# A change to a kernel

A Trainium2 kernel in Tile. Each change is traced through the code before it is run; then its result is given, and at the end why.

## The inputs

From the reference program:

~~~python
kernel_name = 'mk_xattn_seq_d1_seqx_r4_2f29ba'
~~~

The reference program's inputs, by name, type and shape:

~~~text
x: float32 [8, 256, 512]
ctx_2048: float32 [8, 256, 512]
L0_xattn_ln1_w: float32 [512]
L0_xattn_ln1_b: float32 [512]
L0_xattn_ln2_w: float32 [512]
L0_xattn_ln2_b: float32 [512]
L0_xattn_maa_x: float32 [512]
L0_xattn_maa_w1: float32 [512, 160]
L0_xattn_maa_w2: float32 [5, 32, 512]
L0_xattn_maa_stack: float32 [5, 512]
L0_xattn_time_decay: float32 [512]
L0_xattn_decay_w1: float32 [512, 64]
L0_xattn_decay_w2: float32 [64, 512]
L0_xattn_faaaa: float32 [32, 16]
L0_xattn_Wr: float32 [512, 512]
L0_xattn_Wk: float32 [512, 512]
L0_xattn_Wv: float32 [512, 512]
L0_xattn_Wg: float32 [512, 512]
L0_xattn_Wo: float32 [512, 512]
L0_xattn_gn_w: float32 [512]
L0_xattn_gn_b: float32 [512]
L0_xattn_ffn_maa_k: float32 [512]
L0_xattn_ffn_maa_r: float32 [512]
L0_xattn_ffn_Wk: float32 [512, 512]
L0_xattn_ffn_Wr: float32 [512, 512]
L0_xattn_ffn_Wv: float32 [512, 512]
~~~

## The kernel

This version passes the check below.

~~~python
import heapq
from contextlib import ExitStack
import concourse.bass as bass
import concourse.tile as tile
from concourse import mybir
from concourse._compat import with_exitstack
F32 = mybir.dt.float32
AF = mybir.ActivationFunctionType
ALU = mybir.AluOpType
P = 128
NB, T, E = 8, 256, 512
H, S = 32, 16
NK = E // P
NQ = NK // 2
HT = T // 2
NT = T // P
HB = P // S
MAA, DEC = 32, 64
EPS = 1e-5
VECS = ["ln1_w", "ln1_b", "ln2_w", "ln2_b", "maa_x", "maa_0", "maa_1", "maa_2", "maa_3", "maa_4",
        "time_decay", "faaaa", "gn_w", "gn_b", "ffn_maa_k", "ffn_maa_r"]
NVEC = len(VECS)
C_HM, C_MEAN = 0, 32
C_SUM = C_MEAN + 32
C_SEL = C_SUM + P
NCONST = P + C_SEL + 2 * P
class Buf:
    def __init__(self, pool, name, view=lambda t: t):
        self.pool, self.name, self.place, self.left, self.view = pool, name, None, 0, view
        self.writers, self.readers, self.until = [], [], 0.0
        self.before = set()
    def __call__(self):
        return self.view(self.place)
class Part:
    def __init__(self, buf, view):
        self.buf, self.view = buf, view
    def __call__(self):
        return self.view(self.buf())
class Op:
    def __init__(self, engine, us, outs, ins, emit, mode):
        self.engine, self.us, self.emit, self.mode = engine, us, emit, mode
        self.bufs = list(dict.fromkeys([*outs, *ins]))
        self.before, self.after, self.waits = [], [], 0
        self.ready = self.start = self.end = 0.0
        self.number, self.kind = 0, engine + "".join(c for c in self.bufs[0].name if not c.isdigit())
class Plan:
    LATENCY = {"PE": 0.3, "DVE": 0.18, "ACT": 0.16, "POOL": 0.12, "DMA": 0.8}
    SWITCH = {"ACT": 1.3, "PE": 0.1}
    GAP = {"PE": 0.03, "DVE": 0.16, "ACT": 0.04, "POOL": 0.11, "DMA": 0.03}
    def __init__(self):
        self.stages, self.pools, self.bufs = [[]], {}, {}
    def pool(self, name, tiles):
        self.pools[name] = [[0.0, t] for t in tiles]
        self.bufs[name] = []
    def fixed(self, t, name):
        b = Buf(None, name)
        b.place = t
        return b
    def add(self, engine, us, outs, ins, emit, mode=None, into=(), lag=0.0, kb=0, part=False):
        outs, ins, into = ([getattr(b, "buf", b) for b in bs] for bs in (outs, ins, into))
        op = Op(engine, us, outs, ins, emit, mode)
        op.lag, op.wire = self.LATENCY[engine] + lag, kb / 245
        op.bufs += [b for b in into if b not in op.bufs]
        edges = set()
        for b in ins:
            edges.update(b.writers)
            b.readers.append(op)
        for b in outs:
            if not part or b.readers or not b.writers or b.writers[0].engine != engine:
                b.before = {*b.writers, *b.readers}
                b.writers, b.readers = [], []
            edges.update(b.before)
            b.writers.append(op)
        for o in edges - {op}:
            op.before.append(o)
            o.after.append(op)
        self.stages[-1].append(op)
    def stage(self):
        self.stages.append([])
        return len(self.stages) - 2
    TURNS = """
        389 659 273 446 513 525 531 621 752 397 431 577 766 828 794 350 679 580 374 359 441 560 170 210 628 546 540 180
        612 129 607 212 489,
        134 440 253 326 135 258 501 113 114 417 222 376 493 473 336 224 49 284 83 136 127 499 44 448 495 426 480 568 365
        159 435 100 694 407 467 443 506 574 806 451 561 391 660 579 295 655 757 353 554 401 274 562 742 770 657 593 743
        802 732 800 285 521 156 550 1 997 619 3 721 288 322 823 849 46 707 784 644 842 817 576 908 439 764 239 787 1005
        1013 677 459 971 338 674 981 2 1050 809 378 1028 975 705,
        206 216 194 502 600 112 176 640 143 71 741 512 138 520 698 255 715 315 298 52 124 722 110 920 724 843 924 635 24
        760 737 801 1019 334 492 54 479 903 345 845 988 0 1004 361 642 664 297 591 822 595 780 645 1056 19 87 687 1044
        1082 811 388 601 1024 1085 929 42 1080 893 1003 1054 319 511 692 360 832 609 1053 105 494 726 390 582 703 1171
        839 1012 1198 30 484 1124 946 4 1157 1127 139 1227 773 712 1257 187 236,
        254 771 131 229 434 116 789 215 158 728 227 923 683 980 408 1067 653 945 291 989 497 1129 589 744 1131 634 851
        1222 331 1081 1051 257 1239 1037 1240 761 412 596 1043 427 1201 559 430 983 1184 976 837 1059 835 398 1086 243
        1336 987 35 681 565 848 1345 581 58 305 1279 474 119 1342 927 691 1309 670 1093 471 948 1378 421 1275 301 786
        469 706 902 1186 1346 1141 1394 1375 649 982 1403 491 678 1361 1119 571 1431 1088 1233 1496 1322 1509,
        256 1383 1450 1461 1473 527 1216 868 504 1498 1487 673 1491 665 676 232 548 1180 697 557 699 1520 507 1419 1514
        1373 1208 1423 1535 615 1061 1344 1551 944 1393 1384 366 1482 1300 1308 1555 1281 1567 648 1164 1576 1148 1583
        1330 1182 1653 1132 585 592 1221 543 539 1658 538 1268 308 1173 1594 1006 1695 1563 1079 1439 1690 1446 1415
        1664 1207 1499 1553 1543 1162 1203 1459 1152 1202 1197 1703 1711 682 1735 1777 1413 1706 1760 197 1719 1768 186
        1785 1175 1603 1814 1622 1605,
        269 1699 702 1715 1725 220 149 954 1674 1704 1723 1779 1781 304 1627 1619 1797 312 163 286 617 1799 1310 1639
        311 1422 1749 1820 1828 536 384 235 1857 1771 1645 1646 1629 1635 1644 1630 1826 126 1835 1436 1618 1864 1325
        1609 1598 1469 1673 1248 1951 189 1527 175 656 1956 1967 1825 40 1832 1902 1647 74 1895 1759 1844 1860 1637 1640
        1642 1636 1638 1770 1893 921 1556 1591 999 1724 95 1920 1269 1650 1949 1964 203 1968 1971 339 1933 1666 1433
        2013 2041 211 2020 1963 2033,
        352 1791 1841 1809 994 1710 1144 1614 1813 1945 1958 1978 463 1167 445 418 1970 541 169 372 405 1998 1158 1306
        2026 510 455 522 551 2049 1776 1083 2061 778 2085 1432 1559 2069 1185 2132 949 1391 2053 1508 1091 1341 1974
        1990 1000 1048 1549 1493 2130 1112 1883 964 957 2156 2042 2183 2067 1174 2120 2139 1060 1160 1272 2092 2154 1580
        2158 482 1206 2167 1329 684 544 2021 1335 1246 1115 1801 2155 1606 93 2218 588 2228 1163 2145 2176 2086 2193
        1009 2244 1866 1114 2233 1877 1065,
        382 2037 622 2161 368 668 960 1092 1542 2142 1095 2199 293 2083 710 753 1100 2192 1528 869 47 1155 1531 1226
        2220 461 1898 1676 1631 2231 2115 1632 2235 729 1665 2082 590 909 894 767 2169 1550 1634 1988 1991 2007 1633
        2200 993 528 1999 1589 2291 420 2294 782 1960 120 2303 320 2330 500 2260 996 2270 2252 1094 1453 2271 671 2178
        2077 1472 1713 1020 2246 476 458 1105 772 316 1977 2278 1657 43 2281 1677 2297 2292 1327 386 2293 2304 1358 2336
        208 2080 2345 1199 1063,
        910 2203 2063 2202 97 2217 1774 144 39 2284 2301 260 2312 283 940 1026 519 1721 1166 643 553 1838 1737 1150 2309
        1950 1928 2331 1922 2334 1930 1936 2054 2058 2196 1859 1925 2055 348 1939 2059 1985 2340 790 1688 1021 1089 1442
        358 1178 1463 1462 2366 109 1953 2369 1757 791 2375 922 2408 1069 2352 1819 150 2351 1379 1852 2355 1145 1142
        1975 1684 1427 2390 2353 530 1104 1410 680 1177 252 2365 1464 1465 2389 2325 130 2381 250 962 2379 503 48 629
        564 2413 2174 1810 2440,
        545 911 866 217 8 1030 905 906 27 272 204 23 26 213 369 873 880 768 867 485 884 891 1018 863 177 762 874 876 750
        450 878 882 990 14 1055 690 1027 688 972 188 356 961 815 1034 549 32 266 793 1029 223 597 84 720 992 912 425 534
        1130 185 259 183 268 1078 792 1074 351 347 810 157 1057 889 179 263 862 1084 349 623 669 805 1113 65 516 193
        1219 779 1179 1140 875 984 456 885 1120 877 385 883 1007 1033 1107 276 146 460 1154 1161 886 470 919 1230 552,
        498 61 1223 556 608 1274 399 393 1402 899 701 1181 31 1225 76 803 415 419 1031 56 807 542 1217 1133 1243 410 672
        1278 90 1251 1294 63 1324 1102 1355 1360 1354 103 1249 64 154 111 816 1349 610 1314 647 1252 1352 363 566 1292
        1193 1287 34 28 36 1416 570 1126 1256 1365 1370 403 1374 1388 1437 496 25 1362 535 1409 171 72 1371 620 1414
        1194 271 1366 953 1454 380 1480 517 1440 1039 1289 1483 1501 783 666 1380 1468 1478 1328 731 1411 1486 1497 69
        1070 1417 1488 1503 1511 1087 1387,
        808 1474 1506 1457 890 184 1538 357 1671 1401 148 709 1392 1510 558 354 1404 422 1529 449 943 1405 804 1539 748
        1512 178 1532 524 675 633 604 1530 641 1565 830 1536 967 1544 101 1258 41 1297 1566 1218 1585 730 1303 1564 1015
        1607 344 759 1537 1123 1613 855 1686 244 248 986 1575 1655 1315 1582 1623 1121 1602 1135 1626 12 15 16 1363 1656
        1429 1700 714 1518 1685 1714 1722 1369 1773 1485 1755 1441 1732 769 1716 1560 1691 1739 1767 1593 624 1661 1730
        238 240 1780 1675 1599 1727 1502 1772 1800 625,
        632 1541 1775 575 928 1807 689 125 1040 518 935 1698 746 1784 950 1264 1265 442 1802 1428 1787 1110 1156 1118
        466 1390 1562 931 1601 81 1762 777 1746 686 1831 938 1816 1769 1808 942 859 1669 578 242 1625 1856 328 1764 1804
        181 870 196 1678 1793 1397 1573 1736 1886 939 1935 1806 1865 1843 1448 1868 362 1914 78 1318 1916 1693 1277 1795
        1242 1833 651 1901 11 1425 1837 1796 1915 1745 1954 1966 1913 1892 1941 1641 1923 404 33 1884 1927 1271 1931
        1726 1946 505 371 1904 1590 1899 1940 1400 1071 1981 605,
        1032 1906 974 1350 1911 1997 55 602 569 59 998 646 192 1592 532 1959 1066 1718 1733 1621 2001 1888 1889 2032 844
        2000 1624 1058 2012 1495 1995 930 1778 1926 2009 1986 2031 1729 2008 916 2046 631 1817 2047 1600 53 1262 1284
        2014 925 1744 2045 1753 2029 1134 775 2076 2101 1319 1654 1430 2073 2072 1869 2068 233 265 2087 2094 1188 1190
        1189 1447 1870 2057 1728 2091 1973 2096 1146 515 1803 1449 2136 333 2089 2050 2110 1313 2151 2162 1890 2113 2170
        245 1451 2109 858 850 2175 1649 2108 1101 2168 1874 1984 2195 2198,
        1424 2181 736 529 452 2213 214 475 2261 483 1232 329 2171 21 104 847 661 45 2090 1337 2184 1153 1192 1196 1595
        2205 1386 75 2221 1952 2204 1948 2022 658 1570 2226 2224 487 1011 1805 2209 719 2190 2206 937 2227 2146 1689
        2207 152 1707 1708 2191 2219 1546 2234 2241 2266 392 1842 437 2237 2250 1972 2248 2249 1993 2262 2275 2245 1316
        1994 704 1241 2259 2188 429 951 141 2240 453 20 2258 2287 1854 2256 2265 1754 2289 162 1187 29 2269 2286 234
        1139 2267 1408 2285 1298 2131 1010 2238 164 2298 788 2313 472,
        1195 2302 13 526 914 2323 37 400 887 829 813 833 262 337 1740 2257 209 321 2315 2018 2310 1261 1301 555 2030
        2307 1266 1149 1295 1170 1752 1238 1320 2135 2333 1017 1861 1568 1395 115 2239 1302 834 1368 2279 2337 1460 2295
        2321 1260 2230 1545 2194 2320 1321 1323 1282 2350 959 2378 2308 2329 836 1738 2332 606 2343 1209 841 2335 1588
        2341 2367 375 2346 201 1137 428 2114 2344 735 464 1515 1829 161 2357 2363 2296 2372 142 1610 2359 1717 2276 2373
        1608 2354 739 2290 2124 1989 2360 2361 237 2371 1900 2382 1500,
        1579 2376 2066 2383 73 2306 2395 205 2441 654 2173 1697 2374 2384 1957 2386 2399 160 2017 1929 2377 1001 118
        2392 1979 2388 1125 2406 1680 1932 2380 207 335 2398 2419 2436 2412 2144 2410 1147 2314 1687 2034 2409 468 2422
        2280 637 1812 1062 228 1023 2040 2416 1850 2426 2127 2254 2460 1848 1072 2404 2431 2402 2429 2349 2438 1490 2439
        1581 195 913 1151 2443 172 508 509 795 2423 2411 2437 477 1212 2453 147 2433 1682 2415 2137 2447 1052 2448 241
        2454 1456 457 2180 2427 2452 1896 901 2456 17 2462 907 630 895 756,
        62 846 1270 717 50 785 153 190 700 1267 364 1312 1293 1376 713 838 1143 616 219 755 1211 1250 140 174 432 1348
        1377 965 327 941 936 1364 1452 454 221 1455 979 1244 933 1304 1276 603 955 1466 563 537 1484 970 478 952 317 424
        1204 1245 1326 1340 1096 1097 1382 1259 38 1494 1098 1311 667 840 1504 1255 1516 1467 1507 1288 1522 122 1526
        860 416 1521 343 267 947 958 1548 1389 342 1540 1213 1022 1237 1253 1572 1475 1615 1099 1305 1554 1470 1561 1412
        438,
        261 1533 827 900 66 968 1002 1234 1372 1247 1547 973 966 1584 1068 892 1652 977 1492 765 367 1399 67 1534 86
        1597 1651 1008 1016 1339 1420 1557 1692 1014 225 1702 1667 1169 198 1228 346 230 776 1628 102 411 108 1444 1731
        1077 77 310 294 1756 275 281 282 1611 1766 1734 1333 1331 1751 1586 1571 1406 1789 926 231 1705 1792 1696 89 594
        1761 1231 613 292 355 465 1285 1477 1786 1840 1168 1818 1476 1471 1748 1701 1858 1758 1742 1919 246 1834 1839
        716 1921 1882,
        251 85 1822 1525 218 151 747 1620 799 861 854 1672 734 1876 1458 313 1885 1359 723 879 693 1254 373 533 586 1871
        978 309 1879 1782 1750 898 1907 1917 1036 1910 1918 1042 1660 145 1668 1741 1887 166 98 1338 614 1903 1937 57
        287 758 956 1942 413 462 444 1357 1955 1398 1612 1962 1552 92 1862 1845 1982 2005 433 1648 2004 2015 852 2060
        2025 991 1894 1980 904 1038 1811 1849 2044 814 2056 1891 2043 2052 1947 1878 1847 1574 1224 2121 377 2065 727
        2104 1317 2138,
        1111 598 1996 1617 60 2071 1505 2016 1694 725 599 1519 2028 2035 2074 325 1827 1853 1821 1347 481 718 341 173
        1159 2038 296 289 1851 2075 2062 2002 2107 1897 2003 1908 2105 915 1046 2079 1558 1396 2119 1049 1418 249 1191
        774 2152 1513 1117 1385 2010 2148 22 1523 324 387 2039 2027 2159 2164 395 685 2123 2102 18 2186 96 247 1172 2189
        394 1183 2122 2177 1578 2165 414 2099 2117 2118 2208 2211 738 2197 2210 781 2128 2153 2216 1047 1215 2222 1235
        2212 2232 91 2129 865,
        749 199 200 751 155 202 2024 2147 1205 1712 1934 1720 1643 2255 1076 302 300 1961 2225 2011 1426 1875 423 618
        2036 2201 2236 856 2093 2166 2187 2048 2277 1283 2283 2272 745 1025 1872 1517 1438 5 6 1035 995 918 1041 1604
        1681 1351 1670 1683 2143 2134 402 2125 2112 2149 2273 381 1709 486 323 1045 2179 2229 2305 2140 864 881 2300
        2311 133 168 1783 2133 2242 2126 2098 2088 2215 2243 2316 639 1765 2317 1296 68 2263 2247 2328 583 1236 1976
        1855 2339 638 733 1790 1176,
        80 626 2322 1136 106 932 663 2348 812 627 740 1747 818 1912 2172 934 2019 2338 1064 1138 123 819 1909 1798 1291
        2342 2347 611 1090 2282 2356 2299 2268 2362 1280 2116 2326 2368 1489 1965 1830 167 2051 191 2370 70 132 88 270
        1116 2106 488 2387 636 573 299 1367 2393 2420 406 871 872 584 2163 2403 2319 94 1343 2442 547 1108 2432 1165 436
        2396 567 985 2185 318 1987 2364 2318 514 2417 306 2324 2418 409 2449 2445 587 1743 307 1356 2459 2023 2455 1299
        2465 2425,
        1969 2385 1109 1924 1992 2414 2391 2397 2394 2434 2428 2424 2407 2157 2160 1679 490 2214 2421 2401 2400 2288
        1824 2274 2100 2264 1103 1128 1106 2444 2435 2358 1662 1788 2064 696 2223 51 137 264 226 340 523 99 2084 1836
        662 2451 1353 1073 1273 1481 182 314 1263 379 370 383 2095 888 1663 1943 1286 1763 2457 2450 1434 82 708 711
        1435 9 7 10 2182 1596 2464 2097 650 963 2458 2461 107 2467 857 121 2468 1479 2470 2471 1944 1863 1983 2479 2327
        1569 2474 117 2478 652,
        1938 1122 1407 2466 572 1880 1881 897 1815 853 2141 2150 969 2251 2463 2469 2430 1200 2111 165 1823 2405 796 754
        831 798 1867 1905 763 917 1421 1381 2473 1445 1524 821 824 1229 396 330 447 278 128 2070 303 825 1616 277 279
        2475 2472 1577 2078 1290 1334 280 1587 820 332 2081 2103 2006 2253 290 695 2476 2477 79 1873 1210 1443 826 896
        2481 2480 1659 2446 1075 1220 1307 797 1794 1214 1332 1846
    """
    def sequence(self, phases):
        rows = iter(self.TURNS.split(","))
        turns = {0: next(rows)}
        for kind in range(3):
            for p in range(NB):
                turns[next(i for k, i in phases[p + kind] if k == kind and i)] = next(rows)
        self.ops = []
        for i, turn in turns.items():
            lot, turn = self.stages[i], turn.split()
            assert len(turn) == len(lot)
            for op, t in zip(lot, turn):
                op.rank = int(t)
            self.ops += lot
        for op in self.ops:
            for b in op.bufs:
                b.left += 1
    def order(self, phases):
        self.sequence(phases)
        free = dict.fromkeys(self.LATENCY, 0.0)
        mode, done, queue, put_off, wire, lanes = dict.fromkeys(free), [], [], [], 0.0, [0.0] * 8
        for n, op in enumerate(self.ops):
            op.number, op.waits = n, len(op.before)
            if not op.waits:
                heapq.heappush(queue, (op.rank, n))
        while queue:
            op = self.ops[heapq.heappop(queue)[1]]
            at = max(free[op.engine], op.ready)
            need = {}
            for b in op.bufs:
                if b.place is None:
                    need[b.pool] = need.get(b.pool, 0) + 1
            at = max([at] + [sorted(s[0] for s in self.pools[p])[n - 1] for p, n in need.items()])
            if at == float("inf"):
                put_off.append(op)
                continue
            if op.wire:
                at = max(at, lanes.pop(0))
            if op.mode and op.mode != mode[op.engine]:
                at += self.SWITCH[op.engine]
                mode[op.engine] = op.mode
            for b in op.bufs:
                if b.place is None:
                    b.slot = max((s for s in self.pools[b.pool] if s[0] <= at), key=lambda s: s[0])
                    b.slot[0], b.place = float("inf"), b.slot[1]
            op.start, op.end = at, at + op.us
            if op.engine == "PE" and at > free["PE"] + 2:
                op.end += 1.6
            free[op.engine] = landed = op.end
            if op.wire:
                wire = landed = max(wire, op.start + 1.2) + op.wire
                lanes.append(landed + op.lag)
            for b in op.bufs:
                b.left -= 1
                b.until = max(b.until, landed + op.lag)
                if b.pool and not b.left:
                    b.slot[0] = b.until
                    for o in put_off:
                        heapq.heappush(queue, (o.rank, o.number))
                    put_off = []
            for o in op.after:
                same = o.engine == op.engine and op.lag < 1 and not op.wire
                o.ready = max(o.ready, op.end + self.GAP[op.engine] if same else landed + op.lag)
                o.waits -= 1
                if not o.waits:
                    heapq.heappush(queue, (o.rank, o.number))
            done.append(op)
        if len(done) < len(self.ops):
            raise RuntimeError("no piece of work can start: too few buffers")
        self.span = max(op.end for op in done)
        return sorted(done, key=lambda op: op.start)
@with_exitstack
def tile_rwkv_block(
    ctx: ExitStack,
    tc: tile.TileContext,
    x: bass.AP,
    vecs: bass.AP,
    state: bass.AP,
    consts: bass.AP,
    maa_w1: bass.AP,
    maa_w2: bass.AP,
    decay_w1: bass.AP,
    decay_w2: bass.AP,
    wk: bass.AP,
    wv: bass.AP,
    wr: bass.AP,
    wg: bass.AP,
    wo: bass.AP,
    fk: bass.AP,
    fr: bass.AP,
    fv: bass.AP,
    out: bass.AP,
):
    nc = tc.nc
    plan = Plan()
    sb = ctx.enter_context(tc.tile_pool(name="sb", bufs=1))
    pp = ctx.enter_context(tc.tile_pool(name="pp", bufs=1, space=bass.MemoryType.PSUM))
    dram = ctx.enter_context(tc.tile_pool(name="dram", bufs=1, space=bass.MemoryType.DRAM))
    def pool(name, n, shape, space=sb):
        plan.pool(name, [space.tile(shape, F32, tag=f"{name}{i}", name=f"{name}{i}") for i in range(n)])
    def const(name, shape):
        return plan.fixed(sb.tile(shape, F32, tag=name, name=name), name)
    VIEWS = {
        "k": lambda t: t[:, :, 2 : T + 2],
        "r": lambda t: t[:, :, 1 : T + 1],
        "att": lambda t: t[:, 2 : 2 * T + 4].rearrange("p (m t) -> p m t", m=2)[:, :, 0:T],
        "x2": lambda t: t[:, :, 1 : E + 1],
    }
    def new(pool, name):
        return Buf(pool, name, VIEWS.get(pool, lambda t: t))
    def dma(out, in_, dst, kb, src=None, lag=0.0, part=False):
        plan.add("DMA", 0.6, [out] if out else [], [src] if src else [], lambda: nc.sync.dma_start(out=dst(), in_=in_()),
                 lag=lag, kb=kb, part=part)
    def pe(us, outs, ins, emit, mode="full", into=()):
        plan.add("PE", us, outs, ins, emit, mode, into)
    def act(n, out, ins, emit, table=None, pointers=0):
        plan.add("ACT", 0.075 + n * 0.00084 + 0.09 * pointers, [out], ins, emit, table)
    def dve(n, outs, ins, emit, each=1.05):
        plan.add("DVE", 0.065 + n * each / 1e3, outs, ins, emit)
    def gp(n, out, ins, emit, each=1.86):
        plan.add("POOL", 0.1 + n * each / 1e3, [out], ins, emit)
    idt, con, vec = const("idt", [P, P]), const("con", [P, NCONST - P]), const("vec", [P, NK, NVEC + 2 * NB])
    w1, w2a, w2b = const("mw1", [P, NK, 6 * MAA]), const("mw2a", [P, E]), const("mw2b", [2 * MAA, E])
    dw1, dw2 = const("dw1", [P, NK, DEC]), const("dw2", [2 * DEC, E])
    hm = const("hm", [P, NK, 32])
    eh = const("eh", [P, 4])
    W = {n: [const(f"W{n}{h}", [P, 2, E]) for h in range(2)] for n in "kvrg"}
    pool("s0", 2, [P, NK, S])
    pool("cm", 2, [P, NK])
    pool("xt", 1, [P, NT, E])
    pool("xh", 2, [P, E])
    pool("st", 2, [P, 6])
    pool("mv", 2, [P, NT, 2])
    pool("mn", 2, [P, NT])
    pool("rs", 2, [P, NT])
    pool("nm", 2, [P, NT])
    pool("xn", 4, [P, 2, T + 1])
    pool("sx", 4, [P, 2, T])
    pool("mix", 14, [P, 2, T])
    pool("ta", 1, [P, 2, T])
    pool("k", 3, [P, 2, T + 2])
    pool("r", 3, [P, 2, T + 1])
    pool("v", 3, [P, 2, T + 1])
    pool("w", 3, [P, 2, T])
    pool("g", 4, [P, 2, T])
    pool("att", 3, [P, 2 * T + 4])
    pool("vo", 2, [2, P, T], dram)
    pool("vs", 6, [P, 4, T])
    pool("rk", 2, [P, 2, T])
    pool("st8", 6, [P, 4, T])
    pool("sq", 2, [P, E])
    pool("x2", 2, [P, NT, E + 1])
    pool("o", 2, [P, E])
    pool("Ws", 4, [P, 2, E])
    pool("wrep", 1, [P, 4, T], pp)
    pool("ps", 6, [P, 2, T], pp)
    def col(name, k):
        i = VECS.index(name)
        return vec()[:, k, i : i + 1]
    nc.gpsimd.memset(eh()[:, 0:2], EPS)
    nc.gpsimd.memset(eh()[:, 2:4], -0.5)
    for _, t in plan.pools["wrep"]:
        nc.vector.memset(t[:, :, 0:1], 0.0)
    for n, i in (("k", 1), ("v", 0)):
        for _, t in plan.pools[n]:
            nc.gpsimd.memset(t[:, :, i : i + 1], 1.0)
    def load(buf, src, kb):
        dma(buf, lambda: src, buf, kb)
    def pieces(tiles):
        return [Part(t, lambda t, i=i: t[:, i, :]) for t in tiles for i in range(2)]
    def load_pairs(tiles, src):
        for h, t in enumerate(tiles):
            load(t, src[2 * h * P : (2 * h + 2) * P, :].rearrange("(k p) e -> p k e", p=P), 524)
    def load_x(b, kind):
        t = new(kind, f"{kind}{b}")
        load(t, x[b].rearrange("(n p) e -> p n e", p=P), 524)
        return pieces([t])
    def stream(name, src, b):
        tiles = [new("Ws", f"W{name}{b}_{h}") for h in range(2)]
        load_pairs(tiles, src)
        return pieces(tiles)
    def centered_weights():
        cen = new("Ws", "cen")
        dma(cen, lambda: consts[:, NCONST : NCONST + P], lambda: cen()[:, 0, 0:P], 64)
        tiles = [new("Ws", f"Wraw{h}") for h in range(2)]
        load_pairs(tiles, wv)
        raw, wvs = pieces(tiles), pieces(W["v"])
        for k in range(NK):
            ps, w = new("ps", f"psW{k}"), wvs[k]
            for half in range(2):
                def mm(k=k, ps=ps, half=half):
                    for n in range(2):
                        nc.tensor.matmul(
                            ps()[:, half, n * P : (n + 1) * P], lhsT=raw[2 * half + n]()[:, k * P : (k + 1) * P],
                            rhs=cen()[:, 0, 0:P], start=True, stop=True)
                pe(0.46, [ps], [cen, *raw[2 * half : 2 * half + 2]], mm, into=[w])
            act(512, w, [ps], lambda ps=ps, w=w: nc.scalar.copy(w(), ps().rearrange("p m t -> p (m t)")))
    def head_masks():
        for k in range(NK):
            dve(32, [hm], [con, vec], lambda k=k: nc.vector.tensor_scalar(
                hm()[:, k, :], con()[:, C_HM : C_HM + 32], col("faaaa", k), None, ALU.mult))
    def normed(src, which, row, b):
        u = f"{which}_{b}"
        xh = []
        mv, mn, rs, nm = (new(t, f"{t}{u}") for t in ("mv", "mn", "rs", "nm"))
        for n in range(NT):
            st, s = new("st", f"st{u}_{n}"), src[n]
            dve(512, [st], [s], lambda st=st, s=s: nc.vector.bn_stats(out=st(), in_=s()))
            dve(6, [mv], [st], lambda n=n, st=st: nc.vector.bn_aggr(out=mv()[:, n, :], in_=st()), 8)
        act(2, mn, [mv], lambda: nc.scalar.mul(mn(), mv()[:, :, 0], -1.0))
        gp(2, rs, [mv, eh], lambda: nc.gpsimd.tensor_tensor(rs(), mv()[:, :, 1], eh()[:, 0:2], ALU.add), 30)
        gp(2, rs, [rs, eh], lambda: nc.gpsimd.tensor_tensor(rs(), rs(), eh()[:, 2:4], ALU.pow), 250)
        gp(2, nm, [mn, rs], lambda: nc.gpsimd.tensor_tensor(nm(), mn(), rs(), ALU.mult), 30)
        for n in range(NT):
            t, s = new("xh", f"xh{u}_{n}"), src[n]
            act(512, t, [s, nm, rs], lambda n=n, t=t, s=s: nc.scalar.activation(
                t(), s(), AF.Identity, bias=nm()[:, n : n + 1], scale=rs()[:, n : n + 1]), pointers=2)
            xh.append(t)
        xns, sxs = [], []
        i = NVEC + 2 * b + row
        for q in range(NQ):
            xn, sx, ps = new("xn", f"xn{u}_{q}"), new("sx", f"sx{u}_{q}"), new("ps", f"psT{u}_{q}")
            def turn(q=q, ps=ps):
                for m in range(2):
                    k = 2 * q + m
                    for n in range(NT):
                        nc.tensor.transpose(ps()[:, m, n * P : (n + 1) * P], xh[n]()[:, k * P : (k + 1) * P], idt())
            pe(0.45, [ps], [*xh, idt], turn, into=[xn])
            act(2, xn, [vec, ps], lambda q=q, xn=xn: nc.scalar.copy(xn()[:, :, 0:1], vec()[:, 2 * q : 2 * q + 2, i : i + 1]))
            for m in range(2):
                k = 2 * q + m
                act(256, xn, [ps, vec], lambda m=m, k=k, xn=xn, ps=ps: nc.scalar.activation(
                    xn()[:, m, 1 : T + 1], ps()[:, m, :], AF.Identity,
                    bias=col(f"ln{which}_b", k), scale=col(f"ln{which}_w", k)), pointers=2)
            gp(512, sx, [xn], lambda xn=xn, sx=sx: nc.gpsimd.tensor_tensor(
                sx(), xn()[:, :, 0:T], xn()[:, :, 1 : T + 1], ALU.subtract))
            xns.append(xn)
            sxs.append(sx)
        return xns, sxs
    def shifted(xn, sx, by, name):
        ts = []
        for q in range(NQ):
            t = new("mix", f"{name}_{q}")
            for m in range(2):
                act(256, t, [sx[q], vec], lambda q=q, m=m, t=t: nc.scalar.activation(
                    t()[:, m, :], sx[q]()[:, m, :], AF.Copy, scale=col(by, 2 * q + m)), pointers=1)
            gp(512, t, [t, xn[q]], lambda q=q, t=t: nc.gpsimd.tensor_tensor(
                t(), t(), xn[q]()[:, :, 1 : T + 1], ALU.add))
            ts.append(t)
        return ts
    def project(w, src, q, name, into):
        ps = new("ps", name)
        for m in range(2):
            o = (2 * q + m) * P
            def mm(m=m, o=o):
                for k in range(NK):
                    nc.tensor.matmul(
                        ps()[:, m, :], lhsT=w[k]()[:, o : o + P], rhs=src[k // 2]()[:, k % 2, :],
                        start=(k == 0), stop=(k == NK - 1),
                    )
            pe(1.73, [ps], [*w, *src], mm, into=[into])
        return ps
    def project_tokens(w, src, n, name, into):
        ps = new("ps", name)
        for h in range(2):
            def mm(h=h):
                for k in (2 * h, 2 * h + 1):
                    nc.tensor.matmul(
                        ps().rearrange("p m t -> p (m t)"), lhsT=src[h]()[:, k % 2, n * P : (n + 1) * P], rhs=w[k](),
                        start=(k == 0), stop=(k == NK - 1),
                    )
            pe(1.72, [ps], [*src, *w], mm, into=[into])
        return ps
    def halves(ps, i, w, const, src, into):
        def mm():
            for k in range(NK):
                for h in range(2):
                    nc.tensor.matmul(
                        ps()[64 * h : 64 * h + 64, i, 0:HT], lhsT=w(k), rhs=src[k // 2]()[:, k % 2, h * HT : (h + 1) * HT],
                        start=(k == 0), stop=(k == NK - 1))
        pe(0.95, [ps], [const, *src], mm, "columns64", [into])
    def inputs_of_scan(b, got):
        xn, sx = normed(load_x(b, "xt"), 1, 1, b)
        xin = shifted(xn, sx, "maa_x", f"xin{b}")
        px, ta = new("ps", f"psx{b}"), new("ta", f"ta{b}")
        def mm():
            for k in range(NK):
                nc.tensor.matmul(
                    px()[:, 0, :], lhsT=w1()[:, k, 0:P], rhs=xin[k // 2]()[:, k % 2, :], start=(k == 0), stop=(k == NK - 1))
        pe(1.73, [px], [w1, *xin], mm, into=[ta])
        halves(px, 1, lambda k: w1()[:, k, P : P + 2 * MAA], w1, xin, ta)
        act(256, ta, [px], lambda: nc.scalar.activation(ta()[:, 0, :], px()[:, 0, :], AF.Tanh), "exp")
        for h in range(2):
            act(HT, ta, [px], lambda h=h: nc.scalar.activation(
                ta()[0:64, 1, h * HT : (h + 1) * HT], px()[64 * h : 64 * h + 64, 1, 0:HT], AF.Tanh), "exp")
        def mixed(pair):
            x5 = {g: [new("mix", f"x5_{b}_{g}_{q}") for q in range(NQ)] for g in pair}
            ps = {(g, q): new("ps", f"psm{b}_{g}_{q}") for g in pair for q in range(NQ)}
            lots = [[(g, q, w2b, 0, 1) if g == 4 else (g, q, w2a, g, 0) for g in pair] for q in range(NQ)]
            for lot in lots:
                def mm(lot=lot):
                    for m in range(2):
                        for g, q, w2, row, i in lot:
                            lo, k = row * MAA, 2 * q + m
                            nc.tensor.matmul(
                                ps[g, q]()[:, m, :], lhsT=w2()[lo : lo + MAA, k * P : (k + 1) * P],
                                rhs=ta()[lo : lo + MAA, i, :], start=True, stop=True,
                            )
                pe(0.97, [ps[g, q] for g, q, *_ in lot], [ta, w2a, w2b], mm, "rows32", [x5[g][q] for g, q, *_ in lot])
                for g, q, *_ in lot:
                    t, p_ = x5[g][q], ps[g, q]
                    for m in range(2):
                        dve(256, [t], [p_, vec, sx[q]], lambda g=g, q=q, m=m, t=t, p_=p_: nc.vector.scalar_tensor_tensor(
                            t()[:, m, :], p_()[:, m, :], col(f"maa_{g}", 2 * q + m), sx[q]()[:, m, :], ALU.add, ALU.mult), 1.28)
                    gp(512, t, [t, xn[q]], lambda q=q, t=t: nc.gpsimd.tensor_tensor(
                        t(), t(), xn[q]()[:, :, 1 : T + 1], ALU.add))
            return x5
        x5 = mixed((1, 0, 2))
        pd, hd = new("ps", f"psd{b}"), new("w", f"w{b}_0")
        halves(pd, 0, lambda k: dw1()[:, k, :], dw1, x5[1], hd)
        for rows in (slice(0, 64), slice(64, 128)):
            for h in range(2):
                act(HT, hd, [pd], lambda h=h, rows=rows: nc.scalar.activation(
                    hd()[rows, 1, h * HT : (h + 1) * HT], pd()[64 * h : 64 * h + 64, 0, 0:HT], AF.Tanh), "exp")
        ws = [hd, new("w", f"w{b}_1")]
        pw = [new("ps", f"psw{b}_{q}") for q in range(NQ)]
        def mm():
            for m in range(2):
                for q in range(NQ):
                    rows, k = slice(DEC * q, DEC * q + DEC), 2 * q + m
                    nc.tensor.matmul(
                        pw[q]()[:, m, :], lhsT=dw2()[rows, k * P : (k + 1) * P], rhs=hd()[rows, 1, :], start=True, stop=True)
        pe(0.97, pw, [dw2, hd], mm, "rows64", ws)
        for q in range(NQ):
            t = got["w", q] = ws[q]
            for m in range(2):
                act(256, t, [pw[q], vec], lambda m=m, q=q, t=t: nc.scalar.activation(
                    t()[:, m, :], pw[q]()[:, m, :], AF.Exp, bias=col("time_decay", 2 * q + m)), "exp", 1)
        def projected(g, what):
            for q in range(NQ):
                t = got[what, q] = new(what, f"{what}{b}_{q}")
                ps = project(pieces(W[what]), x5[g], q, f"ps{what}{b}_{q}", t)
                lo = int(what == "v")
                act(512, t, [ps], lambda t=t, ps=ps: nc.scalar.copy(t()[:, :, lo : T + lo], ps()))
        projected(0, "k")
        x5.update(mixed((3, 4)))
        projected(2, "v")
        projected(3, "r")
        for q in range(NQ):
            t = got["g", q] = new("g", f"g{b}_{q}")
            ps = project(pieces(W["g"]), x5[4], q, f"psg{b}_{q}", t)
            act(512, t, [ps], lambda t=t, ps=ps: nc.scalar.activation(t(), ps(), AF.Silu), "silu")
    def scan(b, got):
        s0, cm = new("s0", f"s0{b}"), new("cm", f"cm{b}")
        load(s0, state[:, b], 32)
        dve(64, [cm], [s0], lambda: nc.vector.tensor_reduce(cm(), s0(), op=ALU.add, axis=mybir.AxisListType.X))
        act(4, cm, [cm], lambda: nc.scalar.mul(cm(), cm(), -1.0 / S))
        rks, pc = [], new("ps", f"pc{b}")
        for q in range(NQ):
            r, k, rk = got["r", q], got["k", q], new("rk", f"rk{b}_{q}")
            gp(512, rk, [r, k], lambda rk=rk, r=r, k=k: nc.gpsimd.tensor_tensor(rk(), r(), k(), ALU.mult))
            rks.append(rk)
        def mm():
            for m in range(2):
                for i in range(4):
                    nc.tensor.matmul(
                        pc()[32 * i : 32 * i + 32, m, :], lhsT=hm()[:, i // 2 * 2 + m, :], rhs=rks[i // 2]()[:, m, :],
                        start=True, stop=True)
        atts = [new("att", f"att{b}_{q}") for q in range(NQ)]
        pe(0.9, [pc], [hm, *rks], mm, "columns")
        for q in range(NQ):
            for h in range(2):
                act(512, atts[q], [pc], lambda q=q, h=h: nc.scalar.copy(
                    atts[q]()[64 * h : 64 * h + 64], pc()[64 * q : 64 * q + 64]))
        for blk in range(NK):
            q, m = divmod(blk, 2)
            if m == 0:
                att, v = atts[q], got["v", q]
                gp(512, att, [att, v], lambda att=att, v=v: nc.gpsimd.tensor_tensor(
                    att(), v()[:, :, 1 : T + 1], att(), ALU.mult))
                got["att", q] = att
            att, r, k, v, ew = (got[what, q] for what in ("att", "r", "k", "v", "w"))
            if m == 0:
                vo = new("vo", f"vo{b}_{q}")
                plan.add("ACT", 0.37, [vo], [v], lambda v=v, vo=vo: nc.scalar.dma_start(
                    out=vo().rearrange("m p t -> p m t"), in_=v()[:, :, 0:T]), lag=0.0, kb=262)
            if m == 0:
                kp = new("ps", f"kp{b}_{q}")
                act(512, kp, [k], lambda k=k, kp=kp: nc.scalar.copy(kp(), k.place[:, :, 1 : T + 1]))
            w, pat = new("wrep", f"wrep{b}_{blk}"), new("ps", f"pat{b}_{blk}")
            act(4 * T, w, [ew], lambda m=m, w=w, ew=ew: nc.scalar.activation(
                w()[:, :, 1:T], ew()[:, m : m + 1, 0 : T - 1].to_broadcast([P, 4, T - 1]), AF.Exp, scale=-1.0), "exp")
            done = []
            for i in range(4):
                vs, st = (new(p_, f"{p_}{b}_{blk}_{i}") for p_ in ("vs", "st8"))
                dma(vs, lambda i=i, m=m, vo=vo: vo()[m, 32 * i : 32 * i + 32].rearrange("(h j) t -> h (j t)", j=4).unsqueeze(0)
                    .to_broadcast([S, HB, 4 * T]), lambda vs=vs: vs().rearrange("p j t -> p (j t)"), 524, vo, 0.8)
                act(4, vs, [s0, cm], lambda i=i, blk=blk, vs=vs: nc.scalar.activation(
                    vs()[:, :, 0:1], s0()[:, blk, 4 * i : 4 * i + 4].rearrange("p (n o) -> p n o", o=1),
                    AF.Identity, bias=cm()[:, blk : blk + 1]), pointers=1)
                dve(4 * T, [vs], [vs, kp], lambda m=m, vs=vs, kp=kp: nc.vector.tensor_tensor(
                    vs(), vs(), kp()[:, m : m + 1, :].to_broadcast([P, 4, T]), ALU.mult))
                dve(4 * T, [st], [w, vs], lambda w=w, vs=vs, st=st: nc.vector.tensor_tensor_scan(
                    st().rearrange("p n t -> p (n t)"), w().rearrange("p n t -> p (n t)"),
                    vs().rearrange("p n t -> p (n t)"), 0.0, ALU.mult, ALU.add), 2.06)
                gp(4 * T, st, [st, r], lambda m=m, st=st, r=r: nc.gpsimd.tensor_tensor(
                    st(), st(), r()[:, m : m + 1, :].to_broadcast([P, 4, T]), ALU.mult))
                done.append(st)
            def gather(pat=pat, done=done):
                for j in range(4):
                    s = C_SUM + j * 32
                    for i in range(4):
                        nc.tensor.matmul(
                            pat()[32 * i : 32 * i + 32, 0, :], lhsT=con()[:, s : s + 32], rhs=done[i]()[:, j, :],
                            start=(j == 0), stop=(j == 3),
                        )
            pe(1.83, [pat], [con, *done], gather, "columns")
            dve(256, [att], [pat, att], lambda m=m, att=att, pat=pat: nc.vector.tensor_tensor(
                att()[:, m, :], pat()[:, 0, :], att()[:, m, :], ALU.add))
    def by_block(t):
        return t() if len(t().shape) == 3 else t().rearrange("p (m t) -> p m t", m=2)
    def rest(b, got):
        sqs = []
        for q in range(NQ):
            att, sq = got["att", q], new("sq", f"sq{b}_{q}")
            act(512, sq, [att], lambda sq=sq, att=att: nc.scalar.activation(
                sq().rearrange("p (m t) -> p m t", m=2), att(), AF.Square))
            sqs.append(sq)
        pv, rs = new("ps", f"pv{b}"), sqs[0]
        def mm():
            for blk in range(NK):
                rows = slice(32 * blk, 32 * blk + 32)
                nc.tensor.matmul(
                    pv()[rows, 0, :], lhsT=con()[:, C_MEAN : C_MEAN + 32], rhs=sqs[blk // 2]()[:, blk % 2 * T : blk % 2 * T + T],
                    start=True, stop=True)
        pe(0.47, [pv], [con, *sqs], mm, "columns")
        act(256, rs, [pv, eh], lambda: nc.scalar.activation(
            rs()[:, 0:T], pv()[:, 0, :], AF.Sqrt, bias=eh()[:, 0:1]), "sqrt", 1)
        dve(256, [rs], [rs], lambda: nc.vector.reciprocal(rs()[:, 0:T], rs()[:, 0:T]), 6.25)
        if b == NB - 1:
            pr = [new("ps", f"psr{b}_{q}") for q in range(NQ)]
            def mm():
                for m in range(2):
                    for q in range(NQ):
                        rows, s = slice(64 * q, 64 * q + 64), C_SEL + m * P
                        nc.tensor.matmul(
                            pr[q]()[:, m, :], lhsT=con()[rows, s : s + P], rhs=rs()[rows, 0:T], start=True, stop=True)
            pe(0.97, pr, [con, rs], mm, "rows64")
        ys = []
        for q in range(NQ):
            att, g = got["att", q], got["g", q]
            if b == NB - 1:
                dve(512, [att], [pr[q], att], lambda att=att, ps=pr[q]: nc.vector.tensor_tensor(att(), ps(), att(), ALU.mult))
            else:
                rsb = new("rk", f"rsb{b}_{q}") if q else sqs[1]
                for n in range(2):
                    for i in range(4):
                        rows = slice(32 * i, 32 * i + 32)
                        dma(rsb, lambda blk=2 * q + n: rs()[32 * blk : 32 * blk + 32, 0:T],
                            lambda n=n, rows=rows, rsb=rsb: by_block(rsb)[rows, n, :], 32, rs, 0.0, True)
                gp(512, att, [att, rsb], lambda att=att, rsb=rsb: nc.gpsimd.tensor_tensor(
                    att(), att(), by_block(rsb), ALU.mult))
            for m in range(2):
                blk = 2 * q + m
                act(256, att, [att, vec], lambda m=m, blk=blk, att=att: nc.scalar.activation(
                    att()[:, m, :], att()[:, m, :], AF.Identity, bias=col("gn_b", blk), scale=col("gn_w", blk)), None, 2)
            gp(512, g, [g, att], lambda g=g, att=att: nc.gpsimd.tensor_tensor(g(), att(), g(), ALU.mult))
            ys.append(g)
        Wo = stream("o", wo, b)
        x2 = load_x(b, "x2")
        for n in range(NT):
            t, ps = x2[n], project_tokens(Wo, ys, n, f"pso{b}_{n}", x2[n])
            dve(512, [t], [ps, t], lambda t=t, ps=ps: nc.vector.tensor_tensor(
                t(), ps().rearrange("p m t -> p (m t)"), t(), ALU.add))
        xn, sx = normed(x2, 2, 0, b)
        xk = shifted(xn, sx, "ffn_maa_k", f"xk{b}")
        Wfk = stream("fk", fk, b)
        kk = []
        for q in range(NQ):
            t = new("mix", f"kk{b}_{q}")
            ps = project(Wfk, xk, q, f"psfk{b}_{q}", t)
            act(512, t, [ps], lambda t=t, ps=ps: nc.scalar.activation(t(), ps(), AF.Relu))
            act(512, t, [t], lambda t=t: nc.scalar.activation(t(), t(), AF.Square))
            kk.append(t)
        xr = shifted(xn, sx, "ffn_maa_r", f"xr{b}")
        Wfr = stream("fr", fr, b)
        os = []
        for n in range(NT):
            o = new("o", f"o{b}_{n}")
            ps = project_tokens(Wfr, xr, n, f"psfr{b}_{n}", o)
            act(512, o, [ps], lambda o=o, ps=ps: nc.scalar.activation(
                o(), ps().rearrange("p m t -> p (m t)"), AF.Sigmoid), "sig")
            os.append(o)
        Wfv = stream("fv", fv, b)
        for n in range(NT):
            o, t = os[n], x2[n]
            ps = project_tokens(Wfv, kk, n, f"psfv{b}_{n}", o)
            dve(512, [o], [o, ps], lambda o=o, ps=ps: nc.vector.tensor_tensor(
                o(), o(), ps().rearrange("p m t -> p (m t)"), ALU.mult))
            gp(512, o, [o, t], lambda o=o, t=t: nc.gpsimd.tensor_tensor(o(), o(), t(), ALU.add))
            dma(None, o, lambda n=n: out[b, n * P : (n + 1) * P, :], 256, o)
    load(idt, consts[:, 0:P], 64)
    load(con, consts[:, P:NCONST], 224)
    load(vec, vecs, 64)
    load(w1, maa_w1.rearrange("(k p) j -> p k j", p=P), 384)
    load(w2a, maa_w2[0:4].rearrange("g j e -> (g j) e"), 256)
    load(w2b, maa_w2[4:6].rearrange("g j e -> (g j) e"), 128)
    load(dw1, decay_w1.rearrange("(k p) j -> p k j", p=P), 128)
    load(dw2, decay_w2, 256)
    for n, src in (("k", wk), ("r", wr), ("g", wg)):
        load_pairs(W[n], src)
    head_masks()
    centered_weights()
    phases = [[] for _ in range(NB + 2)]
    phases[0].append((0, plan.stage()))
    for b in range(NB):
        got = {}
        for i, stage in enumerate((inputs_of_scan, scan, rest)):
            stage(b, got)
            phases[b + i].append((i, plan.stage()))
    with tc.manual_schedule():
        for op in plan.order(phases):
            op.emit()
def _constants(np):
    p = np.arange(P)
    head, head_v = p % HB, p // 4 % HB
    con = np.zeros((P, NCONST - P), np.float32)
    con[:, C_HM : C_HM + 32] = head[:, None] == np.arange(32)[None, :] // 4
    con[:, C_MEAN : C_MEAN + 32] = (head_v[:, None] == np.arange(32)[None, :] // 4) / S
    for i in range(4):
        for h in range(HB):
            con[:, C_SUM + 32 * i + 4 * h + i] = head == h
            con[32 * i + 4 * h, C_SEL + P * (i % 2) : C_SEL + P * (i % 2 + 1)] = head_v == h
    same = head_v[:, None] == head_v[None, :]
    return np.concatenate([np.eye(P), con, np.eye(P) - same / S], axis=1).astype(np.float32)
def kernel(**inputs):
    import numpy as np
    import concourse.bacc as bacc
    from concourse.bass_utils import run_bass_kernel_spmd
    pre = "L0_xattn_"
    x = np.ascontiguousarray(inputs["x"])
    ctx_ = np.asarray(inputs["ctx_2048"])
    a = {k[len(pre) :]: np.asarray(v) for k, v in inputs.items() if k.startswith(pre)}
    def by_channel(v):
        v = v.reshape(NK, HB, S, *v.shape[1:])
        return np.ascontiguousarray(v.swapaxes(1, 2)).reshape(E, *v.shape[3:])
    def as_v(v):
        v = v.reshape(NK, HB, 4, 4, *v.shape[1:])
        return np.ascontiguousarray(v.transpose(0, 3, 1, 2, *range(4, v.ndim))).reshape(E, *v.shape[4:])
    named = {**a, **{f"maa_{g}": a["maa_stack"][g] for g in range(5)}}
    named["gn_w"], named["gn_b"] = as_v(a["gn_w"]), as_v(a["gn_b"])
    named["time_decay"], named["faaaa"] = by_channel(a["time_decay"]), by_channel(a["faaaa"].reshape(E))
    rows = [named[v] for v in VECS] + [ctx_[b, i] for b in range(NB) for i in range(2)]
    vecs = np.stack(rows).reshape(len(rows), NK, P).transpose(2, 1, 0)
    s0 = ctx_[:, 2 : 2 + S].reshape(NB, NK, HB, S, 4, 4).transpose(3, 2, 0, 1, 5, 4).reshape(P, NB, NK, S)
    w1 = a["maa_w1"]
    arrays = {
        "x": x,
        "vecs": vecs,
        "state": s0,
        "consts": _constants(np),
        "maa_w1": np.concatenate([w1, w1[:, 4 * MAA :]], axis=1),
        "maa_w2": np.concatenate([a["maa_w2"], a["maa_w2"][4:]], axis=0),
        "decay_w1": a["decay_w1"],
        "decay_w2": np.concatenate([by_channel(a["decay_w2"].T).T] * 2, axis=0),
        "wk": by_channel(a["Wk"]).T,
        "wv": as_v(a["Wv"]),
        "wr": by_channel(a["Wr"]).T,
        "wg": as_v(a["Wg"]).T,
        "wo": as_v(a["Wo"].T),
        "fk": a["ffn_Wk"].T,
        "fr": a["ffn_Wr"].T,
        "fv": a["ffn_Wv"].T,
    }
    arrays = {f"in_{k}": np.ascontiguousarray(v) for k, v in arrays.items()}
    nc = bacc.Bacc("TRN2", target_bir_lowering=False, num_devices=1, dynamic_dma_scratch_size=1024)
    args = [
        nc.dram_tensor(k, v.shape, mybir.dt.from_np(v.dtype), kind="ExternalInput").ap() for k, v in arrays.items()
    ]
    args.append(nc.dram_tensor("out_0", (NB, T, E), F32, kind="ExternalOutput").ap())
    with tile.TileContext(nc) as tc:
        tile_rwkv_block(tc, *args)
    r = run_bass_kernel_spmd(nc, [arrays], core_ids=[0])
    return r.results[0]["out_0"]
~~~

## The check

Each version is built for the chip and then run in the instruction-level simulator with its race detector on. The run must end, and the outputs must be finite and agree with the reference within bounds. A version can fail by a data race, a semaphore race, a deadlock, NaN or inf, wrong values, a read of memory that it has not written, or a refusal by the build. The simulator fills memory that was never written with NaN and refuses most reads of bytes that still belong to an earlier tile. Tile gives a tile its slot at its first write; tiles of one tag take their slots in the order in which the code first writes them, while other ready work may be reordered; a deadlock over slots is found when the kernel is built.

## Change 1, to the kernel above

~~~diff
--- before.py
+++ after.py
@@ -42,10 +42,12 @@
         self.bufs = list(dict.fromkeys([*outs, *ins]))
         self.before, self.after, self.waits = [], [], 0
         self.ready = self.start = self.end = 0.0
+        self.keep = 0
         self.number, self.kind = 0, engine + "".join(c for c in self.bufs[0].name if not c.isdigit())
 class Plan:
     LATENCY = {"PE": 0.3, "DVE": 0.18, "ACT": 0.16, "POOL": 0.12, "DMA": 0.8}
     SWITCH = {"ACT": 1.3, "PE": 0.1}
+    KEEP = 0.8
     GAP = {"PE": 0.03, "DVE": 0.16, "ACT": 0.04, "POOL": 0.11, "DMA": 0.03}
     def __init__(self):
         self.stages, self.pools, self.bufs = [[]], {}, {}
@@ -237,13 +239,14 @@
             if op.mode and op.mode != mode[op.engine]:
                 at += self.SWITCH[op.engine]
                 mode[op.engine] = op.mode
+            fresh = op.bufs[0].place is None
             for b in op.bufs:
                 if b.place is None:
                     b.slot = max((s for s in self.pools[b.pool] if s[0] <= at), key=lambda s: s[0])
                     b.slot[0], b.place = float("inf"), b.slot[1]
             op.start, op.end = at, at + op.us
-            if op.engine == "PE" and at > free["PE"] + 2:
-                op.end += 1.6
+            if op.engine == "PE" and fresh:
+                op.keep = min(8, int(self.KEEP * (at - free["PE"]) / 0.43))
             free[op.engine] = landed = op.end
             if op.wire:
                 wire = landed = max(wire, op.start + 1.2) + op.wire
@@ -357,6 +360,8 @@
         return vec()[:, k, i : i + 1]
     nc.gpsimd.memset(eh()[:, 0:2], EPS)
     nc.gpsimd.memset(eh()[:, 2:4], -0.5)
+    first = plan.pools["o"][0][1]
+    nc.vector.memset(first[:, 0 : P + T], 1.0)
     for _, t in plan.pools["wrep"]:
         nc.vector.memset(t[:, :, 0:1], 0.0)
     for n, i in (("k", 1), ("v", 0)):
@@ -718,6 +723,9 @@
             phases[b + i].append((i, plan.stage()))
     with tc.manual_schedule():
         for op in plan.order(phases):
+            for _ in range(op.keep):
+                w, t = (first[:, 0:P], first[:, P : P + T]) if op.start < 8 else (idt(), con()[:, 0:T])
+                nc.tensor.matmul(op.bufs[0].place[:, 0, :], lhsT=w, rhs=t, start=True, stop=True)
             op.emit()
 def _constants(np):
     p = np.arange(P)
~~~

### Trace

1. Hunks in order.
 - `Op` gains `keep = 0`.
 - `Plan` gains `KEEP = 0.8`.
 - `order` computes `fresh` before placing buffers. It drops the 1.6 us surcharge and sets `op.keep` to at most 8 for fresh PE ops.
 - `first` is the first `o` tile, [128, 512], with columns 0:384 set to 1.0 on the Vector engine.
 - The emit loop puts `op.keep` extra matmuls before the op. They write `op.bufs[0].place[:, 0, :]` and read `first` when `op.start < 8`, else `idt()` and `con()[:, 0:T]`.

2. Is the output legal? Every PE call passes its `ps` list as `outs`, so `bufs[0]` is a `ps` tile. [P, 2, T] F32 is 2048 bytes, one bank. The output is [128, 256]. With K = 128, M = 128 and N = 256, lhsT and rhs fit. `con` has NCONST - P = 192 + 256 = 448 columns, so 0:256 is in bounds.

3. Could an extra matmul overwrite live data or clear bits of an open group? The Trainium skill's PSUM page says a `first_mm` write clears bits over its whole bank and written quadrants. `fresh` holds only for the op that places the buffer. A slot is reusable only after `b.until` of its last user, so earlier readers are emitted before it. Project groups (k = 0..3), `halves` and `gather` all begin with `start=True` after the extras. The suspicion closes there.

4. Is `first` written before use? The `nc.vector.memset(first[:, 0 : P + T], 1.0)` line precedes the schedule, and columns 0:128 and 128:384 are exactly those read. The `o` buffer's real writer is the Sigmoid in `rest`, emitted later on the same tile, so the write-after-read is tracked. Closed.

5. Who writes `idt` and `con`, and when relative to the extras? Both are plan ops, `load(idt, ...)` and `load(con, ...)`, not preamble. Emission order is `sorted(done, key=lambda op: op.start)`. The question is whether `con` starts before the first extra that reads it. Stage 0 has 33 ranks for 8 + 6 + 4 + 3 + 12 = 33 ops. They give idt 389, con 659, vec 273, w1 446, cen 374, Wraw0 359, Wraw1 441.

6. Time of the first transposes (inputs of batch 0: x load 134, statistics 440/253/326/135, pow chain 501/113/114, xh 417/222, transposes 376 and 49).
 - x starts at 0 and lands at 1.2 + 524/245 = 3.34; it is ready at 4.14.
 - The two `bn_stats` end at 4.74 and 5.34, the two `bn_aggr` at 5.62 and 5.89.
 - The POOL ops run from 6.07 and end at 6.23, 6.94 and 7.21.
 - The two xh activations, 0.685 each from 7.33, end at 8.70; ready is 8.86.
 - `SWITCH["PE"]` adds 0.1, so start is about 8.96, above 8.

7. Is keep nonzero there? The second transpose op (rank 49) pops first. Both become ready when xh lands in the plan, after rank 501 pops and before the 560 of the first centering matmul. The other half of psW0, rank 170, writes the same buffer and waits for that 560. So `free["PE"]` is still 0, and int(0.8 * 8.96 / 0.43) = 16 gives keep = 8. Its `ps` buffer is unplaced, so `fresh` is true. Eight extras read `idt()` and `con()[:, 0:T]`.

8. When does the `con` load start? DMAs with lower rank than 659 and no dependency include 134, 273, 359, 374, 389, 397, 431, 441, 446, 513, 525, 531, 577, 621, plus two state loads at 498 and 545. That is 16. Issue time alone gives 16 * 0.6 = 9.6, already after 8.96. The lanes tighten it: with 8 in flight, the 17th waits for the 9th. The wire lands at 3.34, 3.6, 5.74, 6.0, 6.26, 8.4, 10.5, 12.7, 14.2, so `con` starts near 15. Even without the state loads, the 15th waits for the 7th, past 10.5. Its emission follows the eight extras.

9. What about `idt`? It is the fifth DMA, starting near 2.4, so its load is emitted before 8.96. Only `con` is missing.

10. Could anything else put data in `con`? `const("con", ...)` allocates without writing. The preamble memsets touch `eh`, `first`, `wrep`, `k` and `v` only. Tile derives a wait from an earlier traced write, and here there is none, so the later DMA cannot serve as producer. The real transposes need only `idt` and xh, which is why their plan edges never demanded `con`.

11. Weighing: bank use, bits and `first` close. The read of `con` before its load is fixed by the plan's own numbers on every schedule. The discarded PSUM result does not excuse the operand read. A NaN in the bank would only follow that read, so the forecast is a refusal or report of reading a tile nothing has written.

Verdict before the run: it reads memory that it has not written, or goes out of bounds (chance of passing: 4 in 100).

### Result

The version read memory that it had not written, or went out of bounds.

~~~text
RuntimeError: Attempt to read data for sbuf tensor con_64 (id: 7) accessed memory that's uninitialized
~~~

## Trying a fix

Step 8 found it: `con_64` in the message is the tile `con()` whose load starts near 15, while the extras of step 7 read it at 8.96. The bound 8 in `op.start < 8` is the fault; it must lie past that load.

~~~diff
--- before.py
+++ after.py
@@ -725,5 +725,5 @@
         for op in plan.order(phases):
             for _ in range(op.keep):
-                w, t = (first[:, 0:P], first[:, P : P + T]) if op.start < 8 else (idt(), con()[:, 0:T])
+                w, t = (first[:, 0:P], first[:, P : P + T]) if op.start < 40 else (idt(), con()[:, 0:T])
                 nc.tensor.matmul(op.bufs[0].place[:, 0, :], lhsT=w, rhs=t, start=True, stop=True)
             op.emit()
~~~

Extras before 40 read only `first`, set by the memset. The loads of `con`, near 15.6 with the second x load counted, and of `idt` are then emitted before any extra that reads them. The Sigmoid that reuses `first` follows a scan of 16 passes, each over 3 us on DVE, so it comes after 40. Space and matmul count stay unchanged. The remaining risk is a fault that the early stop hid, such as in PSUM reuse. Chance of passing: 90 in 100.

The patched version passed the check.

The run confirms that the new bound removes the unwritten read; the patched version was not run on a chip. The patch cures the fault and keeps the extras, moving those planned from 8 up to 40 to `first`. The cause's "read it at 8.96" is wrong: the batch 0 transpose starts at 8.86, with two extras. The bound holds for this plan only; listing `con` among the inputs of every PE op that may get extras would tie the read to the load.

## Why change 1 failed

The check decides the case: the operand bytes of a plain matmul may not be read before something writes them, and Tile derives its wait from an earlier traced write. In the kernel before the change, plan edges protected the reads of `con`, since every op that reads `con` lists it in `ins`. The extra matmuls bypass those edges, so only the time bound orders them.

On a chip the operand would be arbitrary bytes and the product is dead, since the op then rewrites the bank; likely only the checker objects (not run). The printed lines do not show the transpose's accumulate flag.

The trace in hindsight. Steps 5 to 8 decided it, and their conclusion holds, but three of them contain errors. Step 7 is right that `keep` is nonzero but wrong that `free["PE"]` is still 0: the first half of psW2 (rank 180) pops before rank 501 and runs on the PE from 6.90 to 7.36, so `free["PE"]` is 7.36 at the transpose, and int(0.8 * (8.86 - 7.36) / 0.43) gives a `keep` of 2, not 8.

Step 6 is therefore wrong to add the switch of 0.1: the mode is already `full`, and the transpose starts at 8.86, still above 8. Step 8 misses the batch 1 `x` load (rank 206), which is released when the batch 0 xh activations free the only `xt` slot, so 17 loads precede `con` and it starts near 15.6.

The message does not name the reading instruction; the two extras before the rank 49 transpose are the likely ones. The bank overwrite and the reuse of `first`, examined in steps 3 and 4, also stand in the patched version, which passed the simulator.

To carry over. When filler instructions are emitted outside a planner's dependency lists and choose operands by a time threshold, compute the planned start of the first filler past the threshold and of the load of each operand, and check that the load is emitted first.
